# A change to a kernel

A Trainium2 kernel in raw Bass. Each change is traced through the code before it is run; then its result is given, and at the end why.

## The inputs

The reference program's inputs, by name, type and shape:

~~~text
x: float32 [2, 256, 64, 64]
L0_conv_gamma: float32 [256]
L0_conv_beta: float32 [256]
L0_conv_W_in: float32 [1024, 256]
L0_conv_conv_w: float32 [512, 1, 4]
L0_conv_conv_b: float32 [512]
L0_conv_W_xp: float32 [48, 512]
L0_conv_W_dt: float32 [512, 16]
L0_conv_b_dt: float32 [512]
L0_conv_A_log: float32 [512, 16]
L0_conv_D: float32 [512]
L0_conv_W_out: float32 [256, 512]
L0_conv_W1: float32 [1024, 256]
L0_conv_b1: float32 [1024]
L0_conv_W2: float32 [256, 1024]
L0_conv_b2: float32 [256]
L0_ffn_W_gat: float32 [256, 16]
L0_ffn_att_src: float32 [4, 4]
L0_ffn_att_dst: float32 [4, 4]
L0_ffn_b_gat: float32 [16]
L0_ffn_ln_gamma: float32 [16]
L0_ffn_ln_beta: float32 [16]
L0_ffn_W1: float32 [4, 256, 512]
L0_ffn_b1: float32 [4, 512]
L0_ffn_W2: float32 [4, 512, 256]
L0_ffn_b2: float32 [4, 256]
L0_ffn_edge_index: int32 [2, 1048576]
L1_conv_weight: float32 [256, 256, 3, 3]
L1_conv_bias: float32 [256]
L1_conv_mask: float32 [256, 256, 6, 6]
L1_ffn_W_gat: float32 [256, 16]
L1_ffn_att_src: float32 [4, 4]
L1_ffn_att_dst: float32 [4, 4]
L1_ffn_b_gat: float32 [16]
L1_ffn_ln_gamma: float32 [16]
L1_ffn_ln_beta: float32 [16]
L1_ffn_W1: float32 [4, 256, 512]
L1_ffn_b1: float32 [4, 512]
L1_ffn_W2: float32 [4, 512, 256]
L1_ffn_b2: float32 [4, 256]
L1_ffn_edge_index: int32 [2, 1048576]
~~~

## The kernel

This version passes the check below. Parts that the changes do not touch are left out, as marked.

~~~python
from contextlib import ExitStack
import numpy as np
import concourse.bass as bass
from concourse import mybir
F32 = mybir.dt.float32
BF16 = mybir.dt.bfloat16
I32 = mybir.dt.int32
U32 = mybir.dt.uint32
ALU = mybir.AluOpType
ACT = mybir.ActivationFunctionType
AX = mybir.AxisListType
P = 128
B, C, HW = 2, 256, 64
L = HW * HW
M = B * L
KB = C // P
T = 512
# ... lines 18 to 28 left out
    def sb(self, name, shape, dt=F32):
        return self.ctx.enter_context(self.nc.sbuf_tensor(f"{self.name}_{name}", shape, dt))
    def ps(self, name, shape, dt=F32):
        return self.ctx.enter_context(self.nc.psum_tensor(f"{self.name}_{name}", shape, dt))
    def sem(self, name):
        s = self.nc.alloc_semaphore(name=f"{self.name}_{name}")
        self.sems.append(s)
        return s
# ... lines 37 to 64 left out
        sb, ps, sem = ph.sb, ph.ps, ph.sem
# ... lines 66 to 76 left out
        ones_mean, ident = sb("ones_mean", [P, P]), sb("ident", [P, P])
        d_diag = sb("d_diag", [P, HM, P])
        eps, one = sb("eps", [P, 1]), sb("one", [P, 1])
        xt, xc, y2, res = (sb(n, [P, KB, T]) for n in ("xt", "xc", "y2", "res"))
        yn = sb("yn", [P, B, KB, T])
        xm = sb("xm", [P, MB, T + 3])
        sq, ea = xm[:, 0:KB, 0:T], xm[:, :, 0:T]
# ... lines 84 to 93 left out
        bank = ps("bank", [P, 8, T])
        B_BANK, DBU, Y_BANK, TURN = 0, 2, 4, 6
        weights_in, a_exp, consts, dd_s, rows_out = (sem(n) for n in ("weights_in", "a_exp", "consts", "dd", "rows_out"))
        x_in_s, res_in, x_stored, out_free = sem("x_in"), sem("res_in"), sem("x_stored"), sem("out_free")
        mean, cent, sqd, var, lns, rst, nrm, yn_s = (sem(n) for n in ("mean", "cent", "sqd", "var", "lns", "rst", "nrm", "yn"))
# ... lines 99 to 119 left out
                def load(q, i, b):
                    if not is_first(q):
                        sp.wait_ge(cent, q)
                    sp.dma_start(xt[:], x_in[b].rearrange("(k p) t -> p k t", p=P)[:, :, bass.ds(i * T, T)]).then_inc(x_in_s, 16)
# ... lines 124 to 143 left out
                def load_residual(i, b):
                    sp.dma_start(res[:], x_in[b].rearrange("(k p) t -> p k t", p=P)[:, :, bass.ds(i * T, T)]).then_inc(res_in, 16)
# ... lines 146 to 231 left out
                def mean_of(q):
                    pe.wait_ge(x_in_s, 16 * q + 16)
                    if not is_first(q):
                        pe.wait_ge(relu_s, MB * q)
                    if not is_early(q):
                        pe.wait_ge(x1_s, KB * (q - 1))
                    for kb in range(KB):
                        mm = pe.matmul(bank[:, TURN], ones_mean[:], xt[:, kb], start=kb == 0, stop=kb == KB - 1)
                    mm.then_inc(mean, 1)
                def var_of(q):
                    pe.wait_ge(sqd, q + 1)
                    for kb in range(KB):
                        mm = pe.matmul(bank[:, TURN], ones_mean[:], sq[:, kb], start=kb == 0, stop=kb == KB - 1)
                    mm.then_inc(var, 1)
# ... lines 246 to 393 left out
                def square(q):
                    act.wait_ge(cent, q + 1)
                    if not is_first(q):
                        act.wait_ge(dt_s, q)
                    act.activation(sq, xc[:], ACT.Square).then_inc(sqd, 1)
                def root(q):
                    act.wait_ge(var, q + 1)
                    act.activation(bank[:, TURN], bank[:, TURN], ACT.Ln, bias=eps[:], scale=SCALE_BOTH).then_inc(lns, 1)
                    act.wait_ge(lns, q + 1)
                    act.activation(bank[:, TURN], bank[:, TURN], ACT.Exp, scale=-0.5).then_inc(rst, 1)
# ... lines 404 to 537 left out
                def centre(q):
                    dve.wait_ge(mean, q + 1)
                    if not is_first(q):
                        dve.wait_ge(yn_s, KB * q)
                    dve.tensor_tensor(xc[:], xt[:], bcast(bank[:, TURN], KB), ALU.subtract).then_inc(cent, 1)
# ... lines 543 to 618 left out
NB = M // P
HEADS, EXPERTS = 4, 4
HC = HEADS * EXPERTS
# ... lines 622 to 626 left out
SUB = T // P
# ... lines 628 to 640 left out
class Graph:
    def __init__(self, nc, ctx, name):
        def sb(n, shape, dt=F32):
            return ctx.enter_context(nc.sbuf_tensor(f"{name}_{n}", shape, dt))
        self.h = sb("h", [P, NB, TW])
        self.a_dst = sb("a_dst", [P, NB, HEADS])
        self.top = sb("top", [P, HEADS])
        self.last = sb("last", [P, TW])
        self.count = sb("count", [P, NB])
        self.agg = sb("agg", [P, NB, TW])
        self.more = sb("more", [1, 1], I32)
# ... lines 652 to 656 left out
        self.tn = nc.dram_tensor(f"{name}_tn", (B, C, L), F32, kind="Internal").ap()
def rows(ap, n=P):
# ... lines 659 to 662 left out
        sb, ps, sem = ph.sb, ph.ps, ph.sem
        w_gat = sb("w_gat", [P, KB, HC])
        att = sb("att", [P, 2, HC])
        ones_mean, eps = sb("ones_mean", [P, P]), sb("eps", [P, 1])
        xt, xc, sq, tn = (sb(n, [P, B, KB, T]) for n in ("xt", "xc", "sq", "tn"))
        lnv, rstd = sb("lnv", [P, T]), sb("rstd", [P, B, T])
        prod, part_top = sb("prod", [P, 2, SUB, HC]), sb("part_top", [P, HEADS])
# ... lines 670 to 675 left out
        weights_in, consts, free = (sem(n) for n in ("weights_in", "consts", "free"))
        x_loaded, stored = [sem("x_loaded0"), sem("x_loaded1")], [sem("stored0"), sem("stored1")]
        mean, cent, sqd, var, lns, rst, tn_s = (sem(n) for n in ("mean", "cent", "sqd", "var", "lns", "rst", "tn"))
        hp_s, h_s, prod_s, a_s, top_s, all_top, tabled, last_s = (sem(n) for n in ("hp", "h", "prod", "a", "top", "all_top", "tabled", "last"))
# ... lines 680 to 714 left out
                def mean_of(s, i, b):
                    pe.wait_ge(x_loaded[b], 16 * i + 16)
                    pe.wait_ge(cent, s + 1)
                    for kb in range(KB):
                        mm = pe.matmul(mean_b[:, b], ones_mean[:], xt[:, b, kb], start=kb == 0, stop=kb == KB - 1)
                    mm.then_inc(mean, 1)
# ... lines 721 to 746 left out
                def square(s, b):
                    act.wait_ge(cent, s + 3)
                    act.wait_ge(var, s + 1)
                    act.activation(sq[:, b], xc[:, b], ACT.Square).then_inc(sqd, 1)
# ... lines 751 to 768 left out
                def centre(s, b):
                    dve.wait_ge(mean, s + 1)
                    dve.wait_ge(tn_s, s + 1)
                    dve.wait_ge(sqd, s + 1)
                    dve.tensor_tensor(xc[:, b], xt[:, b], bcast(mean_b[:, b], KB), ALU.subtract).then_inc(cent, 1)
# ... lines 774 to 877 left out
     field_s, ff_s, him_s, rows_s, dsts_s, logit_s, lrelu_s, diff_s, weight_s, val_s, lo_s, rhs_s, sum_s, agg_s) = sems
    with ExitStack() as ctx:
        def sb(n, shape, dt=F32):
            return ctx.enter_context(nc.sbuf_tensor(f"{name}_{n}", shape, dt))
# ... lines 882 to 901 left out
        bank = ps("bank", [P, 3, 512])
# ... lines 903 to 1032 left out
        sb, ps, sem = ph.sb, ph.ps, ph.sem
# ... lines 1034 to 1044 left out
        one, minus_one = sb("one", [P, 1]), sb("minus_one", [P, 1])
# ... lines 1046 to 1058 left out
        rows_s = [sem("rows0"), sem("rows1")]
# ... lines 1060 to 1062 left out
        weights_in = sem("weights_in")
# ... lines 1064 to 1265 left out
def experts_phase(nc, name, w, g, x_in, x_out):
    with Phase(nc, name) as ph:
        sb, ps, sem = ph.sb, ph.ps, ph.sem
# ... lines 1269 to 1272 left out
        tmp, last_far, a = (sb(n, [P, NB, HC]) for n in ("tmp", "last_far", "a"))
        ahead = sb("ahead", [P, NB, EXPERTS, EXPERTS])
        mu, var, m1 = sb("mu", [P, NB]), sb("var", [P, NB]), sb("m1", [P, NB])
        eps = sb("eps", [P, 1])
        loaded, eps_s, diag, logit_s, lrelu_s, diff_s, exp_s = (
            sem(n) for n in ("loaded", "eps", "diag", "logit", "lrelu", "diff", "exp"))
        shift_s, far_s, last_far_s, own_s, den_s, sum_s, agg_s = (sem(n) for n in ("shift", "farc", "last_far", "own", "den", "sum", "agg"))
# ... lines 1280 to 1291 left out
        tn, xt, xo = (sb(n, [P, 2, KB, T]) for n in ("tn", "xt", "xo"))
# ... lines 1293 to 1298 left out
        consts = sem("consts")
        in_s, stored = [sem("in0"), sem("in1")], [sem("stored0"), sem("stored1")]
        free, gt_s, up_s, hid_s, down_s, bias_s, acc_s, turn_s, out_s = (
            sem(n) for n in ("free", "gt", "up", "hid", "down", "bias", "acc", "turn", "out"))
        E_ = EXPERTS
        with nc.Block() as block:
            @block.sync
            def _(sp):
                for t, n in ((b_gat, "b_gat"), (ln_g, "ln_gamma"), (ln_b, "ln_beta")):
                    sp.dma_start(t[:], rows(w[n])).then_inc(loaded, 16)
                with sp.Fori(0, TI) as i:
                    for b in range(B):
                        s = i * B + b
                        at = bass.ds(i * T, T)
# ... lines 1313 to 1316 left out
            def _(pool):
                pool.memset(ident[:], 0.0).then_inc(consts, 1)
                pool.wait_ge(consts, 1)
                pool.affine_select(out=ident[:], in_=ident[:], compare_op=ALU.not_equal, fill=1.0, base=0,
                                   pattern=[[-1, P]], channel_multiplier=1).then_inc(consts, 1)
# ... lines 1322 to 1334 left out
            def _(pe):
                pe.wait_ge(consts, 2)
                with pe.Fori(0, TI) as i:
                    for b in range(B):
                        s = i * B + b
                        pe.wait_ge(in_s[b], 32 * i + 32)
                        for e in range(E_ + 1):
# ... lines 1342 to 1347 left out
                            if e > 0:
                                pe.wait_ge(hid_s, FEB * (E_ * s + e) + FEB)
                                for sub in range(SUB):
                                    n = SUB * (E_ * s + e - 1) + sub
                                    pe.wait_ge(acc_s, n - 1 + SUB)
                                    half = down[:, sub % 2, 0]
# ... lines 1354 to 1363 left out
            def _(act):
# ... lines 1365 to 1385 left out
            def _(dve):
# ... lines 1387 to 1435 left out
                dve.tensor_tensor(s4[:], s4[:], col(var[:]).to_broadcast([P, NB, EXPERTS]), ALU.mult).then_inc(s4_s, 1)
# ... lines 1437 to 1442 left out
                for k in range(EXPERTS):
                    for j0, j1, op in ((0, k, ALU.is_ge), (k + 1, EXPERTS, ALU.is_gt)):
                        if j1 > j0:
                            dve.tensor_tensor(ahead[:, :, k, j0:j1], s4[:, :, j0:j1], s4[:, :, k:k + 1].to_broadcast([P, NB, j1 - j0]), op).then_inc(ahead_s, 1)
                    if k == 0:
                        dve.wait_ge(max_s, 1)
                        dve.tensor_tensor(e4[:], s4[:], col(m1[:]).to_broadcast([P, NB, EXPERTS]), ALU.subtract).then_inc(less_s, 1)
# ... lines 1450 to 1459 left out
                dve.tensor_tensor(g.gate[:], e4[:], col(m1[:]).to_broadcast([P, NB, EXPERTS]), ALU.mult).then_inc(gate_s, 1)
                dve.wait_ge(gate_s, 1)
                with dve.Fori(0, TI) as i:
                    for b in range(B):
# ... lines 1464 to 1486 left out
                        dve.tensor_tensor(xo[:, b], turned[:], xt[:, b], ALU.add).then_inc(out_s, 1)
TILE_OUT, TILE_IN, KERNEL = 4, 6, 3
NT = HW // TILE_OUT
TP = TILE_IN * TILE_IN
HALF_T = NT // 2
HALF_R = HW // 2
N_T = HALF_T * NT
ROWS = HALF_R + 2
WIDE = HW + 2
def kernel_points_phase(nc, name, w, points):
    with Phase(nc, name) as ph:
        sb, sem = ph.sb, ph.sem
        k9 = sb("k9", [P, KB, KERNEL, KERNEL, C])
        half = sb("half", [P, TILE_IN, KERNEL, C])
        mask = sb("mask", [P, TILE_IN, TILE_IN, C])
        s0, s1 = sb("s0", [P, TILE_IN, C]), sb("s1", [P, TILE_IN, C])
        one = sb("one", [P, 1])
        loaded, mask_in, step, masked = sem("loaded"), [sem(f"mask_in{k}") for k in range(TILE_IN)], sem("step"), sem("masked")
        one_s, kept = sem("one"), sem("kept")
# ... lines 1506 to 1508 left out
        with nc.Block() as block:
            @block.sync
            def _(sp):
                for kb in range(KB):
                    sp.dma_start(k9[:, kb].rearrange("p i j o -> p (i j o)"), k_d[:, kb]).then_inc(loaded, 16)
                for n, (kb, t) in enumerate(chunks):
                    if kb:
                        sp.wait_ge(masked, n - TILE_IN + 1)
                    sp.dma_start(mask[:, t], mask_d[:, kb, t]).then_inc(mask_in[t], 16)
            @block.gpsimd
            def _(pool):
                pool.memset(one[:], 1.0).then_inc(one_s, 1)
            @block.scalar
            def _(act):
                act.wait_ge(one_s, 1)
                for kb, t in chunks:
                    act.wait_ge(mask_in[t], 16 * kb + 16)
                    act.activation(mask[:, t], mask[:, t], ACT.Identity, scale=-1.0, bias=one[:]).then_inc(kept, 1)
            @block.vector
            def _(dve):
                done = [0]
                def then(ins):
                    ins.then_inc(step, 1)
                    done[0] += 1
                    dve.wait_ge(step, done[0])
                def expand(w0, w1, w2, out, n):
# ... lines 1535 to 1538 left out
                    for k, op in ((1, ALU.add), (2, ALU.subtract)):
                        then(dve.tensor_tensor(b, a, w1, op))
                        then(dve.tensor_scalar(out(k), b, -1.0 / 6, None, ALU.mult))
                    then(dve.scalar_tensor_tensor(out=a, in0=w0, scalar=0.25, in1=w2, op0=ALU.mult, op1=ALU.add))
                    for k, f in ((3, 0.5), (4, -0.5)):
                        then(dve.scalar_tensor_tensor(out=b, in0=w1, scalar=f, in1=a, op0=ALU.mult, op1=ALU.add))
                        then(dve.tensor_scalar(out(k), b, 1.0 / 6, None, ALU.mult))
                dve.wait_ge(loaded, 16 * KB)
                for kb in range(KB):
                    expand(k9[:, kb, 0], k9[:, kb, 1], k9[:, kb, 2], lambda t: half[:, t], KERNEL)
                    expand(half[:, :, 0], half[:, :, 1], half[:, :, 2], lambda u: points[:, kb, u], TILE_IN)
                    for t in range(TILE_IN):
                        n = kb * TILE_IN + t
                        dve.wait_ge(kept, n + 1)
                        dve.tensor_tensor(points[:, kb, :, t], points[:, kb, :, t], mask[:, t], ALU.mult).then_inc(masked, 1)
                dve.wait_ge(masked, KB * TILE_IN)
# ... lines 1555 to 1784 stand in the diff
        with nc.sbuf_tensor(f"{name}_near_key", [P, EC + PICKS], F32) as near_key, nc.sbuf_tensor(f"{name}_far_key", [P, EC], F32) as far_key:
            features_phase(nc, f"{name}_features", w, g, x_in, near_key, far_key)
            edges_phase(nc, f"{name}_edges", w, g, near_key, far_key)
            rest_passes(nc, f"{name}_rest", g, near_key, far_key, rest_sems)
        experts_phase(nc, f"{name}_experts", w, g, x_in, x_out)
def build(nc, a, out):
    x1, x2, x3 = (nc.dram_tensor(n, (B, C, L), F32, kind="Internal").ap() for n in ("x1", "x2", "x3"))
    rest_sems = [nc.alloc_semaphore(name=f"rest_{n}") for n in REST_SEMS]
    def layer(prefix):
        return {k[len(prefix):]: v for k, v in a.items() if k.startswith(prefix)}
    mamba_phase(nc, layer("L0_conv_"), a["x"], x1)
    graph_experts(nc, "g0", layer("L0_ffn_"), x1, x2, rest_sems)
    conv = layer("L1_conv_")
    with nc.sbuf_tensor("points", [P, KB, TILE_IN, TILE_IN, C], F32) as points:
        kernel_points_phase(nc, "kernels", conv, points)
# ... lines 1800 to 1824 left out
~~~

## The check

Each version is built for the chip and then run in the instruction-level simulator with its race detector on. The run must end, and the outputs must be finite and agree with the reference within bounds. A version can fail by a data race, a semaphore race, a deadlock, NaN or inf, wrong values, a read of memory that it has not written, or a refusal by the build. The simulator fills memory that was never written with NaN and refuses most reads of bytes that still belong to an earlier tile.

## Change 1, to the kernel above

~~~diff
--- before.py
+++ after.py
@@ -1555,230 +1555,413 @@
 def winograd_phase(nc, name, w, points, x_in, x_out):
     with Phase(nc, name) as ph:
         sb, ps, sem = ph.sb, ph.ps, ph.sem
-        ones_mean, eps, bias = sb("ones_mean", [P, P]), sb("eps", [P, 1]), sb("bias", [P, KB])
-        v = sb("v", [P, KB, ROWS, WIDE])
-        xt, sq = sb("xt", [P, 2, KB, T]), sb("sq", [P, KB, T])
-        r = sb("r", [P, TILE_IN, HALF_T, WIDE])
-        pts = sb("pts", [P, KB, TILE_IN, TILE_IN, N_T])
+        same, other = sb("same", [P, P]), sb("other", [P, P])
+        eps, bias = sb("eps", [P, 1]), sb("bias", [P, KB])
+        PHASE, RUN = TILE_OUT, NT + 1
+        SPAN, G3 = PHASE * RUN - 1, TILE_IN // 2
+        v = sb("v", [P, KB, ROWS, PHASE, RUN])
+        xt, sq, rstd = sb("xt", [P, 2, KB, T]), sb("sq", [P, KB, T]), sb("rstd", [P, 2, T])
+        xt_e, sq_e, rstd_e = sb("xt_e", [P, KB, HW]), sb("sq_e", [P, KB, HW]), sb("rstd_e", [P, HW])
+        r = sb("r", [P, KB, G3, HALF_T, SPAN])
+        pts = sb("pts", [P, TILE_IN, 2, KB, G3, N_T])
         prod = sb("prod", [P, TILE_IN, TILE_IN, N_T])
         s1 = sb("s1", [P, TILE_OUT, TILE_IN, N_T])
-        rstd = s1[:, :, :, :].rearrange("p a u n -> p (a u n)")
-        y = sb("y", [P, HALF_R, HW])
-        res = sb("res", [P, HALF_R * HW])
-        tmp = [sb(f"tmp{k}", [P, TILE_IN * N_T]) for k in range(2)]
+        y, res = sb("y", [P, HALF_R, HW]), sb("res", [P, HALF_R * HW])
+        tmp = sb("tmp", [P, 2 * TILE_OUT * N_T])
+        spare = s1[:].rearrange("p a u n -> p (a u n)")
         bank = ps("bank", [P, 8, T])
-        G4 = 4
-        n_g = TP // G4
-        consts, weights_in, res_in, stored = (sem(n) for n in ("consts", "weights_in", "res_in", "stored"))
-        x_loaded = [sem("x_loaded0"), sem("x_loaded1")]
-        mean, cent, sqd, var, lns, rst, v_s, clean = (sem(n) for n in ("mean", "cent", "sqd", "var", "lns", "rst", "v", "clean"))
-        rows_s, pts_s, prod_s, copied, out_s, step = (sem(n) for n in ("rows", "pts", "prod", "copied", "out", "step"))
-        pieces = [[(0, 8), (8, 8), (16, 8), (24, 8), (32, 1)], [(31, 1), (32, 8), (40, 8), (48, 8), (56, 8)]]
-        NP_ = len(pieces[0])
-        N_PX = sum(n for _, n in pieces[0]) * HW
-        def piece(s, k):
-            row, n = pieces[s % 2][k]
-            at = row + 1 - (s % 2) * HALF_R
-            begin = sum(m for _, m in pieces[s % 2][:k]) * HW
-            return s * NP_ + k, n * HW, slice(at, at + n), slice(begin, begin + n * HW)
+        RING, VAR, CEN = 3, 3, 4
+        N_G = 2 * TILE_IN
+        GN = G3 * N_T
+        consts, weights_in = sem("consts"), sem("weights_in")
+        x_in_s, xe_in, res_in, stored = [sem("x_in0"), sem("x_in1")], sem("xe_in"), sem("res_in"), sem("stored")
+        cen, sqd, var, lns, rst, norm_s = (sem(n) for n in ("cen", "sqd", "var", "lns", "rst", "norm"))
+        cen_e, sqd_e, var_e, lns_e, rst_e, norm_e = (sem(n) for n in ("cen_e", "sqd_e", "var_e", "lns_e", "rst_e", "norm_e"))
+        border_s, rtmp, rows_s, ctmp, pts_s = (sem(n) for n in ("border", "rtmp", "rows", "ctmp", "pts"))
+        prod_s, copied, sum_s, out_s, added = (sem(n) for n in ("prod", "copied", "sum", "out", "added"))
         n_steps = 2 * B
         x_px = x_in.rearrange("b (k p) t -> b p k t", p=P)
         o_px = x_out.rearrange("b (k p) t -> b p k t", p=P)
+        PIECES, PR = 4, T // HW
+        def first_row(s, j):
+            return (s % 2) * HALF_R + j * PR
+        def edge_row(s):
+            return HALF_R if s % 2 == 0 else HALF_R - 1
+        def at_row(s, row):
+            return row + 1 - (s % 2) * HALF_R
+        def phases(px):
+            return px.rearrange("p (r w q) -> p r q w", q=PHASE, w=NT)
+        def copies_until(n, g):
+            return (N_G + 2) * n + g + 1 + (2 if g > 0 else 0)
         with nc.Block() as block:
             @block.sync
             def _(sp):
+                def load_edge(s):
+                    if s:
+                        sp.wait_ge(cen_e, s)
+                    row = edge_row(s)
+                    sp.dma_start(xt_e[:], x_px[s // 2, :, :, row * HW:(row + 1) * HW]).then_inc(xe_in, 16)
+                def load(s, j):
+                    q = PIECES * s + j
+                    if q > 1:
+                        sp.wait_ge(cen, q - 1)
+                    row = first_row(s, j)
+                    sp.dma_start(xt[:, q % 2], x_px[s // 2, :, :, row * HW:(row + PR) * HW]).then_inc(x_in_s[q % 2], 16)
+                def load_residual(s, ob):
+                    n = KB * s + ob
+                    if n:
+                        sp.wait_ge(stored, 16 * n)
+                    sp.dma_start(res[:], x_px[s // 2, :, ob, (s % 2) * HALF_R * HW:(s % 2 + 1) * HALF_R * HW]).then_inc(res_in, 16)
+                load(0, 0)
+                load(0, 1)
+                load_edge(0)
                 with nc.allow_non_contiguous_dma(reason="a short vector"):
                     sp.dma_start(bias[:], w["bias"].rearrange("(k p) -> p k", p=P)).then_inc(weights_in, 16)
-                def load(s):
-                    for k, (row, n) in enumerate(pieces[s % 2]):
-                        q = s * NP_ + k
-                        if q > 1:
-                            sp.wait_ge(cent, q - 1)
-                        sp.dma_start(xt[:, q % 2, :, 0:n * HW], x_px[s // 2, :, :, row * HW:(row + n) * HW]).then_inc(x_loaded[q % 2], 16)
-                load(0)
+                load(0, 2)
+                load(0, 3)
                 for s in range(n_steps):
-                    b, h = s // 2, s % 2
+                    load_residual(s, 0)
                     if s + 1 < n_steps:
-                        load(s + 1)
-                    for ob in range(KB):
-                        if s or ob:
-                            sp.wait_ge(out_s, KB * s + ob)
-                        sp.dma_start(res[:], x_px[b, :, ob, h * HALF_R * HW:(h + 1) * HALF_R * HW]).then_inc(res_in, 16)
+                        load(s + 1, 0)
+                        load(s + 1, 1)
+                        load_edge(s + 1)
+                        load(s + 1, 2)
+                        load(s + 1, 3)
+                    load_residual(s, 1)
             @block.gpsimd
             def _(pool):
-                pool.memset(ones_mean[:], 1.0 / C).then_inc(consts, 1)
+                pool.memset(same[:], -1.0 / C).then_inc(consts, 1)
+                pool.memset(other[:], -1.0 / C).then_inc(consts, 1)
                 pool.memset(eps[:], 1e-6).then_inc(consts, 1)
                 pool.memset(v[:], 0.0).then_inc(consts, 1)
+                pool.wait_ge(consts, 4)
+                pool.affine_select(out=same[:], in_=same[:], compare_op=ALU.not_equal, fill=1.0 - 1.0 / C, base=0,
+                                   pattern=[[-1, P]], channel_multiplier=1).then_inc(consts, 1)
                 for s in range(n_steps):
                     b, h = s // 2, s % 2
                     for ob in range(KB):
-                        pool.wait_ge(out_s, KB * s + ob + 1)
-                        pool.dma_start(o_px[b, :, ob, h * HALF_R * HW:(h + 1) * HALF_R * HW],
-                                       y[:].rearrange("p r c -> p (r c)")).then_inc(stored, 16)
+                        n = KB * s + ob
+                        pool.wait_ge(out_s, 10 * (n + 1))
+                        pool.wait_ge(res_in, 16 * (n + 1))
+                        pool.tensor_tensor(res[:], y[:].rearrange("p r c -> p (r c)"), res[:], ALU.add).then_inc(added, 1)
+                        pool.wait_ge(added, n + 1)
+                        pool.dma_start(o_px[b, :, ob, h * HALF_R * HW:(h + 1) * HALF_R * HW], res[:]).then_inc(stored, 16)
                 pool.wait_ge(stored, 16 * KB * n_steps)
             @block.tensor
             def _(pe):
-                def mean_of(s, k):
-                    q, w_, _, _ = piece(s, k)
-                    pe.wait_ge(x_loaded[q % 2], 16 * (q // 2) + 16)
+                def centre(out, x):
+                    for kb in range(KB):
+                        for k in range(KB):
+                            mm = pe.matmul(phases(out[:, kb]), (same if k == kb else other)[:], phases(x[:, k]), start=k == 0, stop=k == KB - 1)
+                    return mm
+                def minus_square_mean(out, sq_):
+                    for kb in range(KB):
+                        mm = pe.matmul(out, other[:], sq_[:, kb], start=kb == 0, stop=kb == KB - 1)
+                    return mm
+                def centre_of(s, j):
+                    q = PIECES * s + j
+                    pe.wait_ge(x_in_s[q % 2], 16 * (q // 2) + 16)
+                    if q > 1:
+                        pe.wait_ge(norm_s, q - 1)
+                    at = CEN + KB * (q % 2)
+                    centre(bank[:, at:at + KB, :], xt[:, q % 2]).then_inc(cen, 1)
+                def var_of(s, j):
+                    q = PIECES * s + j
+                    pe.wait_ge(sqd, q + 1)
                     if q:
-                        pe.wait_ge(cent, q)
-                    for kb in range(KB):
-                        mm = pe.matmul(bank[:, 6, 0:w_], ones_mean[:], xt[:, q % 2, kb, 0:w_], start=kb == 0, stop=kb == KB - 1)
-                    mm.then_inc(mean, 1)
-                def statistics(s, beside):
-                    mean_of(s, 0)
-                    for k in range(NP_):
-                        q, w_, _, _ = piece(s, k)
-                        beside(2 * k)
-                        if k + 1 < NP_:
-                            mean_of(s, k + 1)
-                        pe.wait_ge(sqd, q + 1)
-                        if q:
-                            pe.wait_ge(lns, q)
-                        for kb in range(KB):
-                            mm = pe.matmul(bank[:, 7, 0:w_], ones_mean[:], sq[:, kb, 0:w_], start=kb == 0, stop=kb == KB - 1)
-                        mm.then_inc(var, 1)
-                        beside(2 * k + 1)
-                def products(s, ob, groups):
-                    pe.wait_ge(pts_s, 12 * KB * (s + 1))
-                    for gr in groups:
-                        c = (s * KB + ob) * n_g + gr
-                        if c >= 6:
-                            pe.wait_ge(copied, c - 5)
-                        for j in range(G4):
-                            u, t = divmod(gr * G4 + j, TILE_IN)
+                        pe.wait_ge(lns, q)
+                    minus_square_mean(bank[:, VAR, :], sq).then_inc(var, 1)
+                def edge_of(s):
+                    pe.wait_ge(xe_in, 16 * (s + 1))
+                    if s:
+                        pe.wait_ge(norm_e, s)
+                    centre(bank[:, 0:KB, GN:GN + HW], xt_e).then_inc(cen_e, 1)
+                def edge_var_of(s):
+                    pe.wait_ge(sqd_e, s + 1)
+                    minus_square_mean(bank[:, 2, GN:GN + HW], sq_e).then_inc(var_e, 1)
+                def products(s, ob, half, us):
+                    pe.wait_ge(pts_s, TILE_IN * (2 * s + half + 1))
+                    n = KB * s + ob
+                    for u in us:
+                        c = N_G * n + half * TILE_IN + u
+                        if c >= RING:
+                            pe.wait_ge(copied, copies_until((c - RING) // N_G, (c - RING) % N_G))
+                        for j in range(G3):
+                            t = half * G3 + j
                             for kb in range(KB):
-                                mm = pe.matmul(bank[:, c % 6, j * N_T:(j + 1) * N_T], points[:, kb, u, t, ob * P:(ob + 1) * P],
-                                               pts[:, kb, u, t], start=kb == 0, stop=kb == KB - 1)
+                                mm = pe.matmul(bank[:, c % RING, j * N_T:(j + 1) * N_T], points[:, kb, u, t, ob * P:(ob + 1) * P],
+                                               pts[:, u, half, kb, j], start=kb == 0, stop=kb == KB - 1)
                         mm.then_inc(prod_s, 1)
-                pe.wait_ge(consts, 3)
-                statistics(0, lambda gr: None)
+                def first_pieces(s):
+                    edge_of(s)
+                    centre_of(s, 0)
+                    centre_of(s, 1)
+                    edge_var_of(s)
+                    var_of(s, 0)
+                    var_of(s, 1)
+                pe.wait_ge(consts, 5)
+                first_pieces(0)
+                centre_of(0, 2)
+                centre_of(0, 3)
+                var_of(0, 2)
+                var_of(0, 3)
                 for s in range(n_steps):
                     if s + 1 < n_steps:
-                        statistics(s + 1, lambda gr: products(s, 0, range(gr, min(gr + 1, n_g))))
+                        first_pieces(s + 1)
+                        products(s, 0, 0, range(0, 3))
+                        centre_of(s + 1, 2)
+                        products(s, 0, 0, range(3, 5))
+                        centre_of(s + 1, 3)
+                        products(s, 0, 0, range(5, 6))
+                        var_of(s + 1, 2)
+                        var_of(s + 1, 3)
                     else:
-                        products(s, 0, range(n_g))
-                    products(s, 1, range(n_g))
+                        products(s, 0, 0, range(6))
+                    products(s, 0, 1, range(6))
+                    products(s, 1, 0, range(6))
+                    products(s, 1, 1, range(6))
             @block.scalar
             def _(act):
-                flat = prod[:].rearrange("p u t n -> p (u t n)")
-                def statistics(s, beside):
-                    if s > 1:
-                        act.wait_ge(out_s, KB * (s - 1))
-                    for k in range(NP_):
-                        q, w_, at, px = piece(s, k)
-                        act.wait_ge(cent, q + 1)
-                        act.activation(sq[:, :, 0:w_].rearrange("p k (r c) -> p k r c", c=HW), v[:, :, at, 1:1 + HW], ACT.Square).then_inc(sqd, 1)
-                        beside(2 * k)
-                        act.wait_ge(var, q + 1)
-                        act.activation(rstd[:, px], bank[:, 7, 0:w_], ACT.Ln, bias=eps[:]).then_inc(lns, 1)
-                        beside(2 * k + 1)
-                    act.wait_ge(lns, NP_ * (s + 1))
-                    act.activation(rstd[:, 0:N_PX], rstd[:, 0:N_PX], ACT.Exp, scale=-0.5).then_inc(rst, 1)
-                def copies(s, ob, groups):
-                    if s or ob:
-                        act.wait_ge(out_s, KB * s + ob)
-                    for gr in groups:
-                        c = (s * KB + ob) * n_g + gr
+                def square(s, j):
+                    q = PIECES * s + j
+                    at = CEN + KB * (q % 2)
+                    act.wait_ge(cen, q + 1)
+                    if q:
+                        act.wait_ge(var, q)
+                    act.activation(sq[:], bank[:, at:at + KB, :], ACT.Square).then_inc(sqd, 1)
+                def log(s, j):
+                    q = PIECES * s + j
+                    act.wait_ge(var, q + 1)
+                    if q > 1:
+                        act.wait_ge(norm_s, q - 1)
+                    act.activation(rstd[:, q % 2], bank[:, VAR, :], ACT.Ln, bias=eps[:], scale=-1.0).then_inc(lns, 1)
+                def root(s, j):
+                    q = PIECES * s + j
+                    act.wait_ge(lns, q + 1)
+                    act.activation(rstd[:, q % 2], rstd[:, q % 2], ACT.Exp, scale=-0.5).then_inc(rst, 1)
+                def edge_square(s):
+                    act.wait_ge(cen_e, s + 1)
+                    if s:
+                        act.wait_ge(var_e, s)
+                    act.activation(sq_e[:], bank[:, 0:KB, GN:GN + HW], ACT.Square).then_inc(sqd_e, 1)
+                def edge_log(s):
+                    act.wait_ge(var_e, s + 1)
+                    if s:
+                        act.wait_ge(norm_e, s)
+                    act.activation(rstd_e[:], bank[:, 2, GN:GN + HW], ACT.Ln, bias=eps[:], scale=-1.0).then_inc(lns_e, 1)
+                def edge_root(s):
+                    act.wait_ge(lns_e, s + 1)
+                    act.activation(rstd_e[:], rstd_e[:], ACT.Exp, scale=-0.5).then_inc(rst_e, 1)
+                def first_pieces(s):
+                    edge_square(s)
+                    square(s, 0)
+                    edge_log(s)
+                    log(s, 0)
+                    square(s, 1)
+                    log(s, 1)
+                    edge_root(s)
+                    root(s, 0)
+                    root(s, 1)
+                def copies(s, ob, half, us):
+                    n = KB * s + ob
+                    if n:
+                        act.wait_ge(sum_s, 10 * n)
+                    for u in us:
+                        c = N_G * n + half * TILE_IN + u
                         act.wait_ge(prod_s, c + 1)
-                        act.copy(flat[:, gr * G4 * N_T:(gr + 1) * G4 * N_T], bank[:, c % 6]).then_inc(copied, 1)
-                act.wait_ge(consts, 3)
-                statistics(0, lambda gr: None)
+                        ready = bank[:, c % RING, 0:GN].rearrange("p (t n) -> p t n", n=N_T)
+                        kept = prod[:, u, half * G3:(half + 1) * G3]
+                        if half == 0 and u == 1:
+                            act.copy(kept[:, 0], ready[:, 0]).then_inc(copied, 1)
+                            act.activation(kept[:, 1], ready[:, 1], ACT.Identity, bias=bias[:, ob:ob + 1]).then_inc(copied, 1)
+                            act.copy(kept[:, 2], ready[:, 2]).then_inc(copied, 1)
+                        else:
+                            act.copy(kept, ready).then_inc(copied, 1)
+                act.wait_ge(consts, 5)
+                act.wait_ge(weights_in, 16)
+                first_pieces(0)
+                square(0, 2)
+                log(0, 2)
+                square(0, 3)
+                log(0, 3)
+                root(0, 2)
+                root(0, 3)
                 for s in range(n_steps):
                     if s + 1 < n_steps:
-                        statistics(s + 1, lambda gr: copies(s, 0, range(gr, min(gr + 1, n_g))))
+                        first_pieces(s + 1)
+                        copies(s, 0, 0, range(0, 3))
+                        square(s + 1, 2)
+                        copies(s, 0, 0, range(3, 6))
+                        log(s + 1, 2)
+                        square(s + 1, 3)
+                        log(s + 1, 3)
+                        root(s + 1, 2)
+                        root(s + 1, 3)
                     else:
-                        copies(s, 0, range(n_g))
-                    copies(s, 1, range(n_g))
+                        copies(s, 0, 0, range(6))
+                    copies(s, 0, 1, range(6))
+                    copies(s, 1, 0, range(6))
+                    copies(s, 1, 1, range(6))
             @block.vector
             def _(dve):
-                dve.wait_ge(consts, 3)
-                dve.wait_ge(weights_in, 16)
-                done = [0]
-                def then(ins):
-                    ins.then_inc(step, 1)
-                    done[0] += 1
-                    dve.wait_ge(step, done[0])
-                def input_points(d, out, a, b, last):
-                    then(dve.scalar_tensor_tensor(out=a, in0=d(2), scalar=-4.0, in1=d(4), op0=ALU.mult, op1=ALU.add))
-                    then(dve.scalar_tensor_tensor(out=b, in0=d(1), scalar=-4.0, in1=d(3), op0=ALU.mult, op1=ALU.add))
-                    dve.tensor_tensor(out(1), a, b, ALU.add).then_inc(last, 1)
-                    dve.tensor_tensor(out(2), a, b, ALU.subtract).then_inc(last, 1)
-                    dve.wait_ge(last, marks[last] + 2)
-                    then(dve.tensor_tensor(a, d(4), d(2), ALU.subtract))
-                    then(dve.tensor_tensor(b, d(3), d(1), ALU.subtract))
-                    dve.scalar_tensor_tensor(out=out(3), in0=b, scalar=2.0, in1=a, op0=ALU.mult, op1=ALU.add).then_inc(last, 1)
-                    dve.scalar_tensor_tensor(out=out(4), in0=b, scalar=-2.0, in1=a, op0=ALU.mult, op1=ALU.add).then_inc(last, 1)
-                    dve.wait_ge(last, marks[last] + 4)
-                    then(dve.scalar_tensor_tensor(out=a, in0=d(2), scalar=-5.0, in1=d(4), op0=ALU.mult, op1=ALU.add))
-                    then(dve.scalar_tensor_tensor(out=b, in0=d(3), scalar=-5.0, in1=d(5), op0=ALU.mult, op1=ALU.add))
-                    dve.scalar_tensor_tensor(out=out(0), in0=d(0), scalar=4.0, in1=a, op0=ALU.mult, op1=ALU.add).then_inc(last, 1)
-                    dve.scalar_tensor_tensor(out=out(5), in0=d(1), scalar=4.0, in1=b, op0=ALU.mult, op1=ALU.add).then_inc(last, 1)
-                    marks[last] += 6
-                    dve.wait_ge(last, marks[last])
-                def output_rows(m, out, a, b):
-                    then(dve.tensor_tensor(a, m(1), m(2), ALU.add))
-                    then(dve.tensor_tensor(b, m(3), m(4), ALU.add))
-                    then(dve.tensor_tensor(out(0), a, b, ALU.add))
-                    then(dve.tensor_tensor(out(0), out(0), m(0), ALU.add))
-                    then(dve.tensor_scalar(b, b, 4.0, None, ALU.mult))
-                    then(dve.tensor_tensor(out(2), a, b, ALU.add))
-                    then(dve.tensor_tensor(a, m(1), m(2), ALU.subtract))
-                    then(dve.tensor_tensor(b, m(3), m(4), ALU.subtract))
-                    then(dve.tensor_scalar(b, b, 2.0, None, ALU.mult))
-                    then(dve.tensor_tensor(out(1), a, b, ALU.add))
-                    then(dve.tensor_tensor(a, a, m(5), ALU.add))
-                    then(dve.tensor_scalar(b, b, 4.0, None, ALU.mult))
-                    then(dve.tensor_tensor(out(3), a, b, ALU.add))
-                marks = {rows_s: 0, pts_s: 0}
-                def norm(s):
-                    h = s % 2
+                count = {s: 0 for s in (border_s, rtmp, rows_s, ctmp, pts_s, sum_s, out_s)}
+                def mark(ins, s):
+                    ins.then_inc(s, 1)
+                    count[s] += 1
+                def wait_all(s):
+                    dve.wait_ge(s, count[s])
+                def normalise(s, j):
+                    q = PIECES * s + j
+                    at, row = CEN + KB * (q % 2), at_row(s, first_row(s, j))
+                    dve.wait_ge(rst, q + 1)
+                    out = v[:, :, row:row + PR, :, 0:NT].rearrange("p k r q w -> p k (r q) w")
+                    centred = bank[:, at:at + KB, :].rearrange("p k (r w) -> p k r w", w=NT)
+                    scale = rstd[:, q % 2].rearrange("p (o r w) -> p o r w", o=1, w=NT).to_broadcast([P, KB, T // NT, NT])
+                    dve.tensor_tensor(out, centred, scale, ALU.mult).then_inc(norm_s, 1)
+                def normalise_edge(s):
+                    row = at_row(s, edge_row(s))
+                    border = 0 if s % 2 == 0 else ROWS - 1
                     if s:
-                        border = 0 if h == 0 else ROWS - 1
-                        then(dve.memset(v[:, :, border, :], 0.0))
-                    for k in range(NP_):
-                        q, w_, at, px = piece(s, k)
-                        dve.wait_ge(mean, q + 1)
-                        dve.wait_ge(x_loaded[q % 2], 16 * (q // 2) + 16)
+                        mark(dve.memset(v[:, :, border], 0.0), border_s)
+                    dve.wait_ge(rst_e, s + 1)
+                    centred = bank[:, 0:KB, GN:GN + HW].rearrange("p k (q w) -> p k q w", w=NT)
+                    scale = rstd_e[:].rearrange("p (o q w) -> p o q w", o=1, w=NT).to_broadcast([P, KB, PHASE, NT])
+                    dve.tensor_tensor(v[:, :, row, :, 0:NT], centred, scale, ALU.mult).then_inc(norm_e, 1)
+                def row_points(s, half):
+                    def d(i):
+                        return v[:, :, i:i + TILE_OUT * (HALF_T - 1) + 1:TILE_OUT].rearrange("p k r q w -> p k r (q w)")[:, :, :, 0:SPAN]
+                    n = KB * HALF_T * SPAN
+                    a, b = (spare[:, k * n:(k + 1) * n].rearrange("p (k r c) -> p k r c", k=KB, c=SPAN) for k in range(2))
+                    def out(t):
+                        return r[:, :, t - half * G3]
+                    if half == 0:
+                        dve.wait_ge(norm_s, PIECES * (s + 1))
+                        dve.wait_ge(norm_e, s + 1)
+                        wait_all(border_s)
+                    wait_all(pts_s)
+                    def scaled(out_, x, f, y_, s):
                         for kb in range(KB):
-                            centred = dve.tensor_tensor(v[:, kb, at, 1:1 + HW], xt[:, q % 2, kb, 0:w_].rearrange("p (r c) -> p r c", c=HW),
-                                                   bank[:, 6, 0:w_].rearrange("p (r c) -> p r c", c=HW), ALU.subtract)
-                            if kb == KB - 1:
-                                centred.then_inc(cent, 1)
-                    dve.wait_ge(cent, NP_ * (s + 1))
-                    dve.wait_ge(rst, s + 1)
-                    top = 1 if h == 0 else 0
-                    inner = v[:, :, top:top + N_PX // HW, 1:1 + HW]
-                    for kb in range(KB):
-                        dve.tensor_tensor(inner[:, kb], inner[:, kb], rstd[:, 0:N_PX].rearrange("p (r c) -> p r c", c=HW), ALU.mult).then_inc(v_s, 1)
-                    dve.wait_ge(v_s, KB * (s + 1))
-                norm(0)
+                            mark(dve.scalar_tensor_tensor(out=out_[:, kb], in0=x[:, kb], scalar=f, in1=y_[:, kb], op0=ALU.mult, op1=ALU.add), s)
+                    if half == 0:
+                        scaled(a, d(2), -4.0, d(4), rtmp)
+                        scaled(b, d(1), -4.0, d(3), rtmp)
+                        wait_all(rtmp)
+                        mark(dve.tensor_tensor(out(1), a, b, ALU.add), rows_s)
+                        mark(dve.tensor_tensor(out(2), a, b, ALU.subtract), rows_s)
+                        wait_all(rows_s)
+                        scaled(a, d(2), -5.0, d(4), rtmp)
+                        wait_all(rtmp)
+                        scaled(out(0), d(0), 4.0, a, rows_s)
+                    else:
+                        mark(dve.tensor_tensor(a, d(4), d(2), ALU.subtract), rtmp)
+                        mark(dve.tensor_tensor(b, d(3), d(1), ALU.subtract), rtmp)
+                        wait_all(rtmp)
+                        scaled(out(3), b, 2.0, a, rows_s)
+                        scaled(out(4), b, -2.0, a, rows_s)
+                        wait_all(rows_s)
+                        scaled(a, d(3), -5.0, d(5), rtmp)
+                        wait_all(rtmp)
+                        scaled(out(5), d(1), 4.0, a, rows_s)
+                def column_points(s, half):
+                    rr = r[:].rearrange("p k t h c -> p (k t h) c")
+                    def d(j):
+                        at = ((PHASE - 1) * RUN - 1, 0, RUN, 2 * RUN)[j % PHASE] + j // PHASE
+                        return rr[:, :, at:at + NT]
+                    def out(u):
+                        return pts[:, u, half].rearrange("p k t (h w) -> p (k t h) w", w=NT)
+                    n = KB * G3 * N_T
+                    a, b, e, f = (spare[:, k * n:(k + 1) * n].rearrange("p (r w) -> p r w", w=NT) for k in range(4))
+                    wait_all(rows_s)
+                    wait_all(pts_s)
+                    wait_all(out_s)
+                    mark(dve.scalar_tensor_tensor(out=a, in0=d(2), scalar=-4.0, in1=d(4), op0=ALU.mult, op1=ALU.add), ctmp)
+                    mark(dve.scalar_tensor_tensor(out=b, in0=d(1), scalar=-4.0, in1=d(3), op0=ALU.mult, op1=ALU.add), ctmp)
+                    mark(dve.tensor_tensor(e, d(4), d(2), ALU.subtract), ctmp)
+                    mark(dve.tensor_tensor(f, d(3), d(1), ALU.subtract), ctmp)
+                    dve.wait_ge(ctmp, count[ctmp] - 2)
+                    mark(dve.tensor_tensor(out(1), a, b, ALU.add), pts_s)
+                    mark(dve.tensor_tensor(out(2), a, b, ALU.subtract), pts_s)
+                    wait_all(ctmp)
+                    mark(dve.scalar_tensor_tensor(out=out(3), in0=f, scalar=2.0, in1=e, op0=ALU.mult, op1=ALU.add), pts_s)
+                    mark(dve.scalar_tensor_tensor(out=out(4), in0=f, scalar=-2.0, in1=e, op0=ALU.mult, op1=ALU.add), pts_s)
+                    dve.wait_ge(pts_s, count[pts_s] - 2)
+                    mark(dve.scalar_tensor_tensor(out=a, in0=d(2), scalar=-5.0, in1=d(4), op0=ALU.mult, op1=ALU.add), ctmp)
+                    mark(dve.scalar_tensor_tensor(out=b, in0=d(3), scalar=-5.0, in1=d(5), op0=ALU.mult, op1=ALU.add), ctmp)
+                    wait_all(ctmp)
+                    mark(dve.scalar_tensor_tensor(out=out(0), in0=d(0), scalar=4.0, in1=a, op0=ALU.mult, op1=ALU.add), pts_s)
+                    mark(dve.scalar_tensor_tensor(out=out(5), in0=d(1), scalar=4.0, in1=b, op0=ALU.mult, op1=ALU.add), pts_s)
+                def sum_rows(s, ob):
+                    diff = tmp[:, 0:TILE_IN * N_T].rearrange("p (u n) -> p u n", n=N_T)
+                    def m(t):
+                        return prod[:, :, t]
+                    def out(p):
+                        return s1[:, p]
+                    dve.wait_ge(copied, copies_until(KB * s + ob, N_G - 1))
+                    wait_all(out_s)
+                    wait_all(rows_s)
+                    wait_all(pts_s)
+                    mark(dve.tensor_tensor(out(1), m(1), m(2), ALU.add), sum_s)
+                    mark(dve.tensor_tensor(out(3), m(3), m(4), ALU.add), sum_s)
+                    mark(dve.tensor_tensor(diff, m(3), m(4), ALU.subtract), sum_s)
+                    dve.wait_ge(sum_s, count[sum_s] - 1)
+                    mark(dve.tensor_tensor(out(0), out(1), out(3), ALU.add), sum_s)
+                    mark(dve.scalar_tensor_tensor(out=out(2), in0=out(3), scalar=4.0, in1=out(1), op0=ALU.mult, op1=ALU.add), sum_s)
+                    wait_all(sum_s)
+                    mark(dve.tensor_tensor(out(1), m(1), m(2), ALU.subtract), sum_s)
+                    mark(dve.tensor_tensor(out(0), out(0), m(0), ALU.add), sum_s)
+                    dve.wait_ge(sum_s, count[sum_s] - 1)
+                    mark(dve.scalar_tensor_tensor(out=out(3), in0=diff, scalar=8.0, in1=out(1), op0=ALU.mult, op1=ALU.add), sum_s)
+                    wait_all(sum_s)
+                    mark(dve.tensor_tensor(out(3), out(3), m(5), ALU.add), sum_s)
+                    mark(dve.scalar_tensor_tensor(out=out(1), in0=diff, scalar=2.0, in1=out(1), op0=ALU.mult, op1=ALU.add), sum_s)
+                def sum_columns(s, ob):
+                    n = TILE_OUT * N_T
+                    a, b = (tmp[:, k * n:(k + 1) * n].rearrange("p (a h c) -> p a h c", a=TILE_OUT, c=NT) for k in range(2))
+                    yv = y[:].rearrange("p (h a) (c q) -> p a h c q", a=TILE_OUT, q=TILE_OUT)
+                    def m(u):
+                        return s1[:, :, u].rearrange("p a (h c) -> p a h c", c=NT)
+                    def out(q):
+                        return yv[:, :, :, :, q]
+                    wait_all(sum_s)
+                    mark(dve.tensor_tensor(a, m(1), m(2), ALU.add), out_s)
+                    mark(dve.tensor_tensor(b, m(3), m(4), ALU.add), out_s)
+                    wait_all(out_s)
+                    mark(dve.tensor_tensor(m(0), a, m(0), ALU.add), out_s)
+                    if s or ob:
+                        dve.wait_ge(added, KB * s + ob)
+                    mark(dve.scalar_tensor_tensor(out=out(2), in0=b, scalar=4.0, in1=a, op0=ALU.mult, op1=ALU.add), out_s)
+                    dve.wait_ge(out_s, count[out_s] - 1)
+                    mark(dve.tensor_tensor(out(0), b, m(0), ALU.add), out_s)
+                    wait_all(out_s)
+                    mark(dve.tensor_tensor(a, m(1), m(2), ALU.subtract), out_s)
+                    mark(dve.tensor_tensor(b, m(3), m(4), ALU.subtract), out_s)
+                    wait_all(out_s)
+                    mark(dve.tensor_tensor(m(5), a, m(5), ALU.add), out_s)
+                    mark(dve.scalar_tensor_tensor(out=out(1), in0=b, scalar=2.0, in1=a, op0=ALU.mult, op1=ALU.add), out_s)
+                    dve.wait_ge(out_s, count[out_s] - 1)
+                    mark(dve.scalar_tensor_tensor(out=out(3), in0=b, scalar=8.0, in1=m(5), op0=ALU.mult, op1=ALU.add), out_s)
+                dve.wait_ge(consts, 5)
+                normalise_edge(0)
+                for j in range(PIECES):
+                    normalise(0, j)
+                row_points(0, 0)
                 for s in range(n_steps):
-                    for kb in range(KB):
-                        n1, n2 = HALF_T * WIDE, TILE_IN * N_T
-                        ta, tb = (t[:, 0:n1].rearrange("p (r c) -> p r c", c=WIDE) for t in tmp)
-                        input_points(lambda i: v[:, kb, i:i + TILE_OUT * (HALF_T - 1) + 1:TILE_OUT, :], lambda t: r[:, t], ta, tb, rows_s)
-                        ta, tb = (t[:, 0:n2].rearrange("p (r c) -> p r c", c=NT) for t in tmp)
-                        rr = r[:].rearrange("p t h c -> p (t h) c")
-                        pp = pts[:, kb].rearrange("p u t (h c) -> p u (t h) c", c=NT)
-                        input_points(lambda j: rr[:, :, j:j + TILE_OUT * (NT - 1) + 1:TILE_OUT], lambda u: pp[:, u], ta, tb, pts_s)
-                        dve.sem_inc(pts_s, 6)
-                        marks[pts_s] += 6
+                    column_points(s, 0)
+                    row_points(s, 1)
                     if s + 1 < n_steps:
-                        norm(s + 1)
+                        wait_all(rows_s)
+                        normalise_edge(s + 1)
+                        normalise(s + 1, 0)
+                        normalise(s + 1, 1)
+                    column_points(s, 1)
+                    if s + 1 < n_steps:
+                        normalise(s + 1, 2)
+                        normalise(s + 1, 3)
+                        row_points(s + 1, 0)
                     for ob in range(KB):
-                        dve.wait_ge(copied, ((s * KB) + ob + 1) * n_g)
-                        ta, tb = (t[:, 0:TILE_IN * N_T].rearrange("p (u n) -> p u n", n=N_T) for t in tmp)
-                        output_rows(lambda t: prod[:, :, t], lambda p: s1[:, p], ta, tb)
-                        if s or ob:
-                            dve.wait_ge(stored, 16 * (KB * s + ob))
-                        ta, tb = (t[:, 0:TILE_OUT * N_T].rearrange("p (q h c) -> p q h c", q=TILE_OUT, c=NT) for t in tmp)
-                        yv = y[:].rearrange("p (h a) (c q) -> p a h c q", a=TILE_OUT, q=TILE_OUT)
-                        output_rows(lambda u: s1[:, :, u].rearrange("p a (h c) -> p a h c", c=NT), lambda q: yv[:, :, :, :, q], ta, tb)
-                        dve.wait_ge(res_in, 16 * (KB * s + ob) + 16)
-                        dve.scalar_tensor_tensor(out=y[:].rearrange("p r c -> p (r c)"), in0=y[:].rearrange("p r c -> p (r c)"),
-                                                 scalar=bias[:, ob:ob + 1], in1=res[:], op0=ALU.add, op1=ALU.add).then_inc(out_s, 1)
+                        sum_rows(s, ob)
+                        sum_columns(s, ob)
+                wait_all(out_s)
 def graph_experts(nc, name, w, x_in, x_out, rest_sems):
     with ExitStack() as ctx:
         g = Graph(nc, ctx, name)
~~~

### Trace

1. The diff, in order.
   - Allocations: `same`/`other` replace `ones_mean`. `v` becomes [P, 2, 34, 4, 17]; `r`, `pts`, `rstd` and `tmp` are reshaped; `xt_e`, `sq_e`, `rstd_e` are new; `spare` aliases `s1`.
   - PSUM: ring banks 0-2, `VAR` in 3, `CEN` pairs 4-5 and 6-7, edges in columns 384:448 of banks 0-2.
   - Semaphores: new sets for full pieces, edge pieces, row/column work and sums.
   - sync: pieces of 8 rows, one edge row, residual gated by `stored`.
   - gpsimd: builds `same`, adds the residual, stores.
   - tensor: `centre` through `phases`, `minus_square_mean`, products in groups of three.
   - scalar: square and log from PSUM, root in SBUF, split copy with bias.
   - vector: normalise into `v`, row and column points by half, shorter sums.

2. Space. HALF_T=8, N_T=128, SPAN=67. Bytes per partition: v 18496, xt 8192, sq 4096, rstd 4096, edge buffers 1280, r 12864, pts 36864, prod 18432, s1 12288, y 8192, res 8192, tmp 4096, same+other 1024, eps and bias 12: 138124. `points` is 73728, so 211852. The usable size in the Trainium skill's SBUF page is about 208 KiB = 212992. It fits by about 1,000 bytes, with unseen outer allocations not counted. PSUM uses exactly 8 banks.

3. Startup. Does anything cycle? `load(0, 2)` waits `cen` 1 and `load(0, 3)` waits 2; PE centres q=0 and 1 with no `norm_s` wait. ACT does edge_square, square 0, edge_log, log 0, square 1 (`var` 1), log 1, roots. PE's `var_of(0,1)` needs `sqd` 2 and `lns` 1, both earlier in that ACT order. DVE normalises q=0, so `centre_of(0, 2)` passes its `norm_s` 1. No cycle.

4. Middle trip s=0 to 1. `first_pieces(1)` needs `norm_e` 1 and `norm_s` 3 and 4, which DVE posts before `row_points(0, 0)`. Products need `pts_s` 6, given by `column_points(0, 0)` (six marks). `centre_of(1, 2)` needs `norm_s` 5 from `normalise(1, 0)`, whose `rst` 5 comes from ACT's `first_pieces(1)`. ACT copies 3-5 need product 5, which follows `centre_of(1, 3)` and `norm_s` 6; that is `normalise(1, 1)`, not held by those copies. Residual (1, 0) waits `stored` 32, which needs step 0's sums; on DVE these follow the normalising of step 1, whose loads sync issues before this wait. On the last trip (s=3) all products run without statistics. No deadlock found.

5. Copy counts. Group u=1 of half 0 posts three increments, so one n posts 14. `copies_until(0,0)`=1, `(0,1)`=4, `(0,11)`=14: agrees. `sum_rows` marks 10 and `sum_columns` marks 10, matching `10 * n` and `10 * (n + 1)`.

6. Reuse. `prod` is rewritten only after `sum_s` 10n. In step s `pts` is overwritten after `sum_rows(s-1, 1)` saw all copies, hence all products. `y` is rewritten after `added`. `res` is reloaded after `stored`. `spare` holds 2144 of 3072 floats for rows and exactly 3072 for columns; `wait_all(out_s)`, `wait_all(pts_s)` and `wait_all(rows_s)` guard its changes of owner. Closed.

7. Shared ring banks. Can edge traffic meet products? `products(s, 0, 0, ...)` writes bank 0 columns 0:384 after `pts_s` 6(2s+1), while DVE's `normalise_edge(s + 1)` comes later than those marks and reads bank 0 columns 384:448. No wait joins them. Bytes are disjoint, but the Trainium skill's PSUM page says two engines in one bank and quadrant collide even at disjoint columns. `edge_of` likewise has no `copied` wait against the last ring copies. This is a real possibility; whether it is reported depends on whether the detector counts same-bank accesses with disjoint bytes. The clearing effect of `start` is harmless, since each PE group closes before the next opens.

8. Statistics. `same` has diagonal 1-1/C and otherwise -1/C; `other` is -1/C; so PSUM holds x minus mean. The variance matmul gives minus the mean square, and `scale=-1.0` with `eps` restores the sign. The bias enters at u=1, t=1, whose coefficient is 1 in all four output rows and columns. Closed.

9. What layout does `v` need? `column_points` reads offsets 50, 0, 17, 34, then 51, 1. For j=1, offset w must be pixel column 4w; for j=2, offset 17+w must be 4w+1; for j=3, 34+w is 4w+2; for j=4, 51+w is 4w+3. So `v[.., q, w]` must hold column 4w+q. Offsets 50 and 16 are zero pads, which serve the left and right borders. The reader is consistent only with that phase order.

10. What layout is written? `normalise` views the bank as `"p k (r w) -> p k r w"` with w=16 and sends block 4r+q, element w to `v[r, q, w]`. So PSUM must already be in phase order: memory 64r+16q+w must hold column 4w+q. Does `centre` do that? It writes `mm = pe.matmul(phases(out[:, kb]), ..., phases(x[:, k]), ...)`. `phases` is `"p (r w q) -> p r q w"`, applied to both output and moving operand. The stream element (r, q, w) is read from address 64r+4w+q and written to address 64r+4w+q. The two permutations cancel, and PSUM keeps natural pixel order.

11. Numbers. Row 0, q=0, w=1: `v` should hold column 4. PSUM address 1 holds column 1, so `v[0, 0, 1]` gets column 1. At q=1, w=0, `v` should hold column 1 but receives PSUM address 16, column 16.

12. Could something else undo it? `sq`, the variance and `rstd` follow PSUM's natural order, so the scale matches its pixel but does not move it. The edge path has the same `centre` and the same split by 16. `row_points` acts per column. The output `yv` is `"(c q)"`, placing tile c's four outputs at 4c+q, which expects true tiles. Nothing compensates. Tile 0 combines pad, columns 0, 16, 32, 48 and 1 instead of pad, 0, 1, 2, 3, 4. The results are finite and wrong at nearly every pixel.

13. Weighing. The layout fault is certain on every schedule and reaches `x_out` through all pieces. The unordered sharing of banks 0 and 1 is a possible earlier report as a bank conflict, but its bytes are disjoint. No deadlock, unwritten read or space refusal appears. The forecast is finite values that disagree with the reference, caused by `phases` standing on both sides of the centring matmul.

Verdict before the run: it gives wrong values (chance of passing: 6 in 100).

### Result

The version was refused by the build.

~~~text
AssertionError: scalar_tensor_tensor: out lowers to [[2048, 128], [64, 4], [256, 8], [4, 16]], which has 3 free dimensions of more than one element; the compiler back end takes at most two besides the partition dimension (contiguous dimensions merge: slice or rearrange the operand so that they do, or issue one scalar_tensor_tensor per outer index) (the compiler back end: "ScalarTensorTensor instruction requires 2D or 3D inputs")
  line 1983, in build: winograd_phase(nc, "winograd", conv, points, x2, x3)
  line 1805, in winograd_phase: @block.vector
  line 1963, in _: sum_columns(s, ob)
  line 1932, in sum_columns: mark(dve.scalar_tensor_tensor(out=out(2), in0=b, scalar=4.0, in1=a, op0=ALU.mult, op1=ALU.add), out_s)
~~~

## Trying a fix

The message says that `out(2)` of the `scalar_tensor_tensor` in `sum_columns` has three free dimensions, where two are allowed. `yv` puts `a` before `h`, so its steps 64, 256 and 4 cannot merge. In the order `h a c` they are 256 = 4 * 64 and 64 = 16 * 4, one run of 512 elements with step 4. The rewritten `out=out(2)`, `out=out(1)` and `out=out(3)` calls set this off. One repair is to give all their operands that order. `m(5)` would still have three dimensions, so here its sum goes into `a` after `out(1)` has read `a`; separate calls per `a` would change the ten marks. Steps 9 to 11 also hold: `phases` on both matmul operands cancels, so only the moving operand may keep it.

~~~diff
--- before.py
+++ after.py
@@ -1653,5 +1653,5 @@
                     for kb in range(KB):
                         for k in range(KB):
-                            mm = pe.matmul(phases(out[:, kb]), (same if k == kb else other)[:], phases(x[:, k]), start=k == 0, stop=k == KB - 1)
+                            mm = pe.matmul(out[:, kb].rearrange("p (r q w) -> p r q w", q=PHASE, w=NT), (same if k == kb else other)[:], phases(x[:, k]), start=k == 0, stop=k == KB - 1)
                     return mm
                 def minus_square_mean(out, sq_):
@@ -1917,8 +1917,8 @@
                 def sum_columns(s, ob):
                     n = TILE_OUT * N_T
-                    a, b = (tmp[:, k * n:(k + 1) * n].rearrange("p (a h c) -> p a h c", a=TILE_OUT, c=NT) for k in range(2))
-                    yv = y[:].rearrange("p (h a) (c q) -> p a h c q", a=TILE_OUT, q=TILE_OUT)
+                    a, b = (tmp[:, k * n:(k + 1) * n].rearrange("p (h a c) -> p h a c", a=TILE_OUT, c=NT) for k in range(2))
+                    yv = y[:].rearrange("p (h a) (c q) -> p h a c q", a=TILE_OUT, q=TILE_OUT)
                     def m(u):
-                        return s1[:, :, u].rearrange("p a (h c) -> p a h c", c=NT)
+                        return s1[:, :, u].rearrange("p a (h c) -> p h a c", c=NT)
                     def out(q):
                         return yv[:, :, :, :, q]
@@ -1937,8 +1937,9 @@
                     mark(dve.tensor_tensor(b, m(3), m(4), ALU.subtract), out_s)
                     wait_all(out_s)
-                    mark(dve.tensor_tensor(m(5), a, m(5), ALU.add), out_s)
                     mark(dve.scalar_tensor_tensor(out=out(1), in0=b, scalar=2.0, in1=a, op0=ALU.mult, op1=ALU.add), out_s)
-                    dve.wait_ge(out_s, count[out_s] - 1)
-                    mark(dve.scalar_tensor_tensor(out=out(3), in0=b, scalar=8.0, in1=m(5), op0=ALU.mult, op1=ALU.add), out_s)
+                    wait_all(out_s)
+                    mark(dve.tensor_tensor(a, a, m(5), ALU.add), out_s)
+                    wait_all(out_s)
+                    mark(dve.scalar_tensor_tensor(out=out(3), in0=b, scalar=8.0, in1=a, op0=ALU.mult, op1=ALU.add), out_s)
                 dve.wait_ge(consts, 5)
                 normalise_edge(0)
~~~

Every operand of the three calls now merges to one free dimension, and `sum_columns` still posts ten marks without new memory. `m(u)` keeps three free dimensions only in `tensor_tensor`, which may have them. The centring output is contiguous in `r q w` order, which `normalise` and the edge path read. The remaining risk is the shared use of ring banks from step 7, or a race that the refusal hid; the bytes there are disjoint, so a pass is more likely. Chance of passing: 76 in 100.

The patched version failed with a data race.

~~~text
PsumBankConflict: PSUM bank conflict (core 0): DVE READ(winograd_bank) and the earlier PE WRITE(winograd_bank) both use PSUM bank 0, partitions 0-31, and nothing orders them: the earlier instruction is PE instruction #6304 and engine DVE is only synchronized with PE instructions through #6298. Two engines may not access one 2048-byte PSUM bank within the same 32-partition quadrant at the same time, reads included and whether or not their bytes overlap (here partitions 0-127 on PE and 0-127 on DVE): the bank is one single-ported RAM per partition and the hardware does not arbitrate. On trn2 the NEFF runs to completion and NRT reports TRAINIUM_NC_ERROR_TYPE_PSUM_COLLISION (NRT_EXEC_COMPLETED_WITH_ERR, code 1004), a colliding read can return corrupted data and a colliding Activation or DVE write is mostly dropped; measured for every pairing of a PE write, an Activation read or write and a DVE read or write in one block, clean across quadrants and across banks. Order the two with a semaphore wait, or put them on different banks. (neuron-cc's scheduler fences such pairs, in a pass concour
~~~

### A second try, on top of the first

The first fault is gone: the version builds, and the bank sharing named in step 7 now shows. DVE reads bank 0 while PE #6304 is ordered only through #6298; the message is cut at its end. The read can only be `normalise_edge`, and the write is likely a product, since `products` awaits `pts_s` but not `norm_e`. DVE posts those marks before it reads `bank[:, 0:KB, GN:GN + HW]`. The same slip stands in `edge_of`: PE writes banks 0 and 1, then 2, without awaiting ACT's last ring copies. A repair must order both handovers. Products of step s must await `norm_e` s + 2, at most `n_steps`; `edge_of(s)` must await all 28 * (s - 1) copies posted before it. Waits keep the ring of three, where moving the edges would cost a bank.

~~~diff
--- before.py
+++ after.py
@@ -1674,4 +1674,6 @@
                 def edge_of(s):
                     pe.wait_ge(xe_in, 16 * (s + 1))
+                    if s > 1:
+                        pe.wait_ge(copied, copies_until(KB * (s - 1) - 1, N_G - 1))
                     if s:
                         pe.wait_ge(norm_e, s)
@@ -1682,4 +1684,5 @@
                 def products(s, ob, half, us):
                     pe.wait_ge(pts_s, TILE_IN * (2 * s + half + 1))
+                    pe.wait_ge(norm_e, min(s + 2, n_steps))
                     n = KB * s + ob
                     for u in us:
~~~

Edge reads now end before any product enters banks 0 to 2, and ring copies end before the next edge. No cycle arises: `normalise_edge(s + 1)` needs only `column_points(s, 0)`, `row_points(s, 1)` and ACT's `first_pieces(s + 1)`, whose matmuls precede the products. The copies awaited belong to step s - 2, whose sums come earlier on DVE. Banks 3 to 7 already pass through ordered waits. A value fault hidden so far is the main risk left. Chance of passing: 85 in 100.

The patched version passed the check.

The run confirms the patch; the patched version was not run on a chip. The `norm_e` wait cures the bank conflict but gives up overlap: half-0 products now also wait for `row_points(s, 1)`. "The same slip stands in `edge_of`" is false: before `load_edge(s)`, sync's `load_residual(s - 1, 0)` waits for `stored`, which follows those copies. The `copied` wait adds no order. No run tested the `phases` hunk alone.

## Why change 1 failed

The message gives the build's rule: a `scalar_tensor_tensor` operand may keep at most two free dimensions after merging. Before the change the permuted `yv` was written only by `tensor_tensor`, and the `scalar_tensor_tensor` on `y` used the flat `"p r c -> p (r c)"`.

The second fault falls under the rule on the Trainium skill's PSUM page: two engines must be ordered whenever they use one bank in one quadrant, even on disjoint columns. Before the change nothing shared the ring: products used banks 0 to 5 and the statistics banks 6 and 7. The change put the edge pieces into the product banks. `pts_s` releases products as soon as their inputs exist, and says nothing of the later edge read. `norm_e` does.

The same permutation on the moving operand and the output of the centring matmul moves nothing; to reorder the pixels it must stand on one side only.

On a chip. The build refuses this version, so no program exists and nothing reaches a chip.

The trace in hindsight. Step 12 quoted `yv` only for the meaning of its pixels. No step wrote its steps and counts for the new `scalar_tensor_tensor` calls, and step 13 found no "space refusal" but left operand legality out. In the changed code, `row_points` issues its `scalar_tensor_tensor` calls through `scaled` once per `kb`, a sign of a limit on dimensions.

The refusal came before any run, so it precedes the forecast's wrong values. The layout fault of steps 9 to 11 follows from the code; no run showed it alone, because the first try mended it together with the refusal.

Step 7 named the sharing of bank 0 by products and `normalise_edge`, and the run bore it out. It left open whether disjoint bytes would be reported, although the rule that it cited does not depend on bytes. Its remark on `edge_of` looked only for a direct `copied` wait: `xe_in` already carries that order through `stored`. The byte total of step 2 and the ten marks each in step 5 recount correctly.

To carry over. When a change puts a `scalar_tensor_tensor` on a permuted or strided view, write each operand's steps and counts, merge neighbours, and check that at most two free dimensions remain. If a reordering repairs one operand, recount the others. When two kinds of data share a PSUM bank, follow the waits for every handover between engines, indirect ones through DMAs included, and ignore whether the bytes are disjoint.
